# Fixed-size expert tiles in a fused scan, layernorm and MoE kernel: expert table moved to the vector engine, high-part cast moved to the scalar engine, weight-load semaphores and norm reduction rescheduled

A Trainium2 kernel in raw Bass, reviewed for correctness before it was run.

## The reference

~~~python
import numpy as np
import jax
import jax.numpy as jnp
def _softmax(x, axis=-1):
    return jax.nn.softmax(x, axis=axis)
def _gelu(x):
    return jax.nn.gelu(x, approximate=True)
def _silu(x):
    return jax.nn.silu(x)
def _sigmoid(x):
    return jax.nn.sigmoid(x)
def _layernorm(x, axis=-1, eps=1e-05):
    m = jnp.mean(x, axis=axis, keepdims=True)
    v = jnp.var(x, axis=axis, keepdims=True)
    return (x - m) / jnp.sqrt(v + eps)
def _scatter_add(tgt, idx, src, axis=0):
    return tgt.at[idx].add(src)
def _segment_sum(src, seg, n):
    return jax.ops.segment_sum(src, seg, n)
kernel_name = 'mk_seq_postln_d1_jaxref_r4_8f288c'
def setup_inputs(seed: int=0):
    np.random.seed(seed)
    _w = jnp.asarray
    def _L0_attn_setup():
        import jax, jax.numpy as jnp
        import numpy as np
        B, T, D = (8, 1024, 256)
        def _ssm_scan(a_bc, bx):
            def combine(e1, e2):
                a1, u1 = e1
                a2, u2 = e2
                return (a1 * a2, a2 * u1 + u2)
            _, y = jax.lax.associative_scan(combine, (a_bc, bx), axis=1)
            return y
        key = jax.random.key(seed)
        k_x, k_a, k_b, k_w, k_bo = jax.random.split(key, 5)
        x = jax.random.normal(k_x, (B, T, D), dtype=jnp.float32)
        a = jax.random.normal(k_a, (D,), dtype=jnp.float32) * 0.5
        b = jax.random.normal(k_b, (D,), dtype=jnp.float32)
        w_out = jax.random.normal(k_w, (D, D), dtype=jnp.float32) * (1.0 / np.sqrt(D))
        b_out = jax.random.normal(k_bo, (D,), dtype=jnp.float32) * 0.01
        return {'x': x, 'a': a, 'b': b, 'w_out': w_out, 'b_out': b_out}
    _L0_attn_in = _L0_attn_setup()
    def _L0_ffn_setup():
        import jax, jax.numpy as jnp
        import numpy as np
        N_EXPERTS = 8
        TOP_K = 2
        key = jax.random.key(seed)
        k1, k2, k3, k4 = jax.random.split(key, 4)
        B, T, C, H, E = (2, 512, 256, 1024, N_EXPERTS)
        x = jax.random.normal(k1, (B, T, C), dtype=jnp.float32)
        router_w = jax.random.normal(k2, (E, C), dtype=jnp.float32) * 0.02
        w1 = jax.random.normal(k3, (E, C, H), dtype=jnp.float32) * (1.0 / np.sqrt(C))
        w2 = jax.random.normal(k4, (E, H, C), dtype=jnp.float32) * (1.0 / np.sqrt(H))
        return {'x': x, 'router_w': router_w, 'w1': w1, 'w2': w2}
    _L0_ffn_in = _L0_ffn_setup()
    _d = {'L0_attn_x': _L0_attn_in['x'], 'L0_attn_a': _L0_attn_in['a'], 'L0_attn_b': _L0_attn_in['b'], 'L0_attn_w_out': _L0_attn_in['w_out'], 'L0_attn_b_out': _L0_attn_in['b_out'], 'L0_ffn_router_w': _L0_ffn_in['router_w'], 'L0_ffn_w1': _L0_ffn_in['w1'], 'L0_ffn_w2': _L0_ffn_in['w2']}
    _x0 = _d['L0_attn_x']
    _d['L0_attn_x'] = jax.random.normal(jax.random.fold_in(jax.random.key(seed), 1), (8, 512, 256), dtype=_x0.dtype)
    del _x0
    return _d
def reference(L0_attn_x, L0_attn_a, L0_attn_b, L0_attn_w_out, L0_attn_b_out, L0_ffn_router_w, L0_ffn_w1, L0_ffn_w2):
    def _L0_attn_ref(x, a, b, w_out, b_out):
        import jax, jax.numpy as jnp
        import numpy as np
        B, T, D = (8, 1024, 256)
        def _ssm_scan(a_bc, bx):
            def combine(e1, e2):
                a1, u1 = e1
                a2, u2 = e2
                return (a1 * a2, a2 * u1 + u2)
            _, y = jax.lax.associative_scan(combine, (a_bc, bx), axis=1)
            return y
        ah = jnp.tanh(a)
        bx = b * x
        a_bc = jnp.broadcast_to(ah, x.shape)
        y = _ssm_scan(a_bc, bx)
        return jnp.einsum('btd,ed->bte', y, w_out) + b_out
    def _L0_ffn_ref(x, router_w, w1, w2):
        import jax, jax.numpy as jnp
        import numpy as np
        N_EXPERTS = 8
        TOP_K = 2
        B, T, C = x.shape
        E = N_EXPERTS
        xf = x.reshape(-1, C)
        logits = jnp.einsum('nc,ec->ne', xf, router_w)
        probs = jax.nn.softmax(logits, axis=-1)
        top_w, top_i = jax.lax.top_k(probs, TOP_K)
        top_w = top_w / jnp.sum(top_w, axis=-1, keepdims=True)
        comb = jnp.einsum('nk,nke->ne', top_w, jax.nn.one_hot(top_i, E, dtype=xf.dtype))
        h = jax.nn.gelu(jnp.einsum('nc,ech->enh', xf, w1), approximate=False)
        y = jnp.einsum('enh,ehc->enc', h, w2)
        out = jnp.einsum('ne,enc->nc', comb, y)
        return out.reshape(B, T, C)
    x = L0_attn_x
    x = _layernorm(x + _L0_attn_ref(x, L0_attn_a, L0_attn_b, L0_attn_w_out, L0_attn_b_out), axis=-1)
    x = _layernorm(x + _L0_ffn_ref(x, L0_ffn_router_w, L0_ffn_w1, L0_ffn_w2), axis=-1)
    return x
_drawn_inputs = setup_inputs
def setup_inputs(seed=0):
    import zlib
    import numpy as np
    out = dict(_drawn_inputs(seed))
    spreads = {}
    factors = {}
    for name, (base, spread) in spreads.items():
        noise = np.random.default_rng([zlib.crc32(name.encode()), seed]).standard_normal(out[name].shape)
        drawn = base * np.exp(spread * noise) if base else spread * noise
        out[name] = jnp.asarray(drawn.astype(out[name].dtype))
    for name, factor in factors.items():
        out[name] = (out[name] * factor).astype(out[name].dtype)
    return out
~~~

## The kernel before

This version passed the check below.

Parts that the change does not touch are left out, as marked.

~~~python
from contextlib import ExitStack
import concourse.bass as bass
from concourse import mybir
F32 = mybir.dt.float32
F16 = mybir.dt.float16
BF16 = mybir.dt.bfloat16
I32 = mybir.dt.int32
U32 = mybir.dt.uint32
ALU = mybir.AluOpType
ACT = mybir.ActivationFunctionType
AX = mybir.AxisListType
P = 128
EPS = 1e-5
XS = 2048.0
S_TOP = 16384.0
def later(c, ring=2):
    return not isinstance(c, int) or c >= ring
def skewed(eng, n, stages, first=0, unroll=2):
    looped = [s for s in stages if s[0] is not None]
    deepest = max(lag for lag, _ in looped)
    lo = max(deepest + 2, first)
    lo += -lo % unroll
# ... lines 23 to 37 left out
def build(nc, x, a, b, w_out, b_out, router_w, w1, w2, out, xh_rows, xs_rows, w_rows):
    B, S, D = x.shape
    E, _, H = w1.shape
    N = B * S
    NT = N // P
    DC = D // P
    HC = H // P
    K = 2
    CT = 2
    CH = CT * P
    NCH = N // CH
    RING = 4
    SUB = 2
    SL = SUB * P
    NJ = (K * N - E) // SL + E
    NQ = NJ * SUB
    FT = 4
    NF = NT // FT
    NH = NT // 2 * K
    WE = DC * H
# ... lines 58 to 64 left out
    with ExitStack() as ctx:
        def sb(name, shape, dt):
            return ctx.enter_context(nc.sbuf_tensor(name, shape, dt))
        def sem(name):
            return ctx.enter_context(nc.semaphore(name))
        def pair(name, n=2):
            return [sem(f"{name}{u}") for u in range(n)]
        bank = [ctx.enter_context(nc.psum_tensor(f"bank{i}", [P, 512], F32)) for i in range(8)]
# ... lines 73 to 135 left out
        uny = sb("uny", [P, 1], F32)
        def rt(name, shape=(P, NT, E), dt=F32):
            return sb(name, list(shape), dt)
        ex, pr = rt("ex"), rt("pr")
# ... lines 140 to 143 left out
        both = rt("both", (P, E, NT), F16)
        ptot, incl, slot = rt("ptot", (P, E, NT)), rt("incl", (P, E, NT)), rt("slot", (P, E, NT))
        cnt, nt, endt, base = rt("cnt", (P, E)), rt("nt", (P, E)), rt("endt", (P, E)), rt("base", (P, E))
        sl = rt("sl", (P, K, NT))
        sli, slr_i, slj_i = (rt(n, (P, K, NT), I32) for n in ("sli", "slr_i", "slj_i"))
        slr, slj = rt("slr", (P, NT * K), F16), rt("slj", (P, NT * K), F16)
        first = rt("first", (P, E))
        full_to = rt("full_to", (1, E))
        past, begun, beyond = (rt(n, (1, NJ, E)) for n in ("past", "begun", "beyond"))
        expert = rt("expert", (1, NJ + 1), I32)
        whole = rt("whole", (1, NJ + 1), I32)
        v0, vs, va, vneg, vk = (rt(n, (P, NQ)) for n in ("v0", "vs", "va", "vneg", "vk"))
        tok = rt("tok", (P, NQ))
        idx = rt("idx", (P, 3, NQ), U32)
        wabT = rt("wabT", (K * NT, P))
        taken[0] = 0
        row1h = parts([P, NH], F16)
# ... lines 161 to 200 left out
        lo_done = sem("lo_done")
        xh_stored = pair("xh_stored", RING)
        xs_stored = pair("xs_stored", RING)
        t2_done = sem("t2_done")
        xsT_done = sem("xsT_done")
        logit_done = sem("logit_done")
        w_loaded = pair("w_loaded")
        sq_done = sem("sq_done")
        sqa_done = sem("sqa_done")
        top_done = sem("top_done")
        scales_ready = sem("scales_ready")
        whi_done = sem("whi_done")
        w_ready = sem("w_ready")
# ... lines 214 to 216 left out
        both_ready = sem("both_ready")
        rank_done = sem("rank_done")
        onehot_ready = sem("onehot_ready")
        onehot_used = sem("onehot_used")
        place_done = sem("place_done")
        route_ready = sem("route_ready")
        tiles_ready = sem("tiles_ready")
        tables_ready = sem("tables_ready")
        ix_ready = sem("ix_ready")
        iw_ready = sem("iw_ready")
        iy_ready = sem("iy_ready")
        wsl_loaded = pair("wsl_loaded")
        wabT_done = sem("wabT_done")
        wab_ready = sem("wab_ready")
# ... lines 231 to 234 left out
        xgT_done = sem("xgT_done")
        xgT_ready = sem("xgT_ready")
        up_done = sem("up_done")
        gelu_done = sem("gelu_done")
        hh_done = sem("hh_done")
        h_ready = sem("h_ready")
        down_done = pair("down_done")
        ys_ready = sem("ys_ready")
        y_added = sem("y_added")
        f_loaded = pair("f_loaded")
        f_stat = sem("f_stat")
        f_mv = sem("f_mv")
        f_std = sem("f_std")
# ... lines 248 to 250 left out
        f_stored = pair("f_stored")
        def apart(eng, semaphore, value):
            eng.wait_ge(semaphore, value)
            eng.sem_inc(passed, 1)
# ... lines 255 to 257 left out
        def _(sp):
            def load_x(c, u, quarter):
                if later(c, RING):
                    sp.wait_ge(xT_done, c - 3)
                    apart(sp, xpb_done, c - 3)
                sp.dma_start(xin[u], x_c[bass.ds(c, 1)].rearrange("a p k d -> (a p) k d")
                             ).then_inc(x_loaded[u], 16)
            def load_matrix(m, e):
                if later(e, 1):
                    apart(sp, w_loaded[m], 16 * e)
                place = wbuf[m][:, bass.ds(e + 1, 1), :].rearrange("p a (c n) -> p (a c) n", c=w_c[m].shape[2])
                sp.dma_start(place, w_c[m][bass.ds(e, 1)].rearrange("a p c n -> (a p) c n")
                             ).then_inc(w_loaded[m], 16)
            def load_w1(c, u, quarter):
                if u % 2 == 0:
                    load_matrix(0, quarter * 2 + u // 2)
            skewed(sp, NCH, [(0, load_x), (4, load_w1)], unroll=RING)
            for e in range(E // 2):
                load_matrix(1, e)
            sp.wait_ge(xT_done, NCH)
            sp.wait_ge(xpb_done, NCH)
            load_matrix(1, 4)
            sp.wait_ge(add_done, NCH)
            load_matrix(1, 5)
            sp.wait_ge(t2_done, NCH)
            sp.wait_ge(lo_done, NCH)
            for r in range(RING):
                sp.wait_ge(xs_stored[r], 16 * (NCH // RING))
            load_matrix(1, 6)
            for r in range(RING):
                sp.wait_ge(xh_stored[r], 16 * (NCH // RING))
            load_matrix(1, 7)
            sp.wait_ge(wabT_ready, 1)
            sp.dma_start(w_rows.rearrange("(n p) o -> n (p o)", p=P), wabT[:, :]).then_inc(w_stored, 16)
            def load_f(c, u, half):
                if later(c):
                    apart(sp, f_loaded[u], 16 * half)
                sp.dma_start(rf[:, bass.ds(c * FT, FT), :], xs_f[bass.ds(c, 1)].rearrange("a p k n -> (a p) k n")
                             ).then_inc(f_loaded[u], 16)
            def store_f(c, u, half):
                apart(sp, f_out, c + 1)
                if later(c):
                    apart(sp, f_stored[u], 16 * half)
                sp.dma_start(out_f[bass.ds(c, 1)].rearrange("a p k d -> (a p) k d"),
                             of[:, bass.ds(c * FT, FT), :]).then_inc(f_stored[u], 16)
            sp.wait_ge(y_added, 16 * NQ)
            skewed(sp, NF, [(0, load_f)])
            skewed(sp, NF, [(0, store_f)])
            for u in range(2):
                sp.wait_ge(f_stored[u], 16 * (NF // 2))
        @block.gpsimd
        def _(pool):
            made = [0]
            def fill(ins):
                made[0] += 1
                ins.then_inc(iota_made, 1)
                pool.wait_ge(iota_made, made[0])
            nc.gpsimd.memset(ones_ch, 1.0)
            nc.gpsimd.memset(eps1[:, :], EPS / XS ** 2)
# ... lines 317 to 333 left out
            nc.gpsimd.memset(one_e[:, :], 1.0).then_inc(consts_made, 1)
            def residual(c, u, quarter):
                pool.wait_ge(x_loaded[u], 16 * (quarter + 1))
                if later(c, RING):
                    pool.wait_ge(add_done, c - 3)
                nc.gpsimd.tensor_tensor(xpb[u], xin[u], bout, ALU.add).then_inc(xpb_done, 1)
            def low_part(c, u, quarter):
                pool.wait_ge(hi_done, c + 1)
                nc.gpsimd.tensor_tensor(xhl[u][:, :, D:2 * D], xs[u], xhl[u][:, :, 0:D], ALU.subtract
                                        ).then_inc(lo_done, 1)
            pool.wait_ge(small_loaded, 16 * 6)
            skewed(pool, NCH, [(0, residual), (3, low_part)], unroll=RING)
            loose = dict(allow_small_or_imprecise_dtypes=True)
            nc.gpsimd.iota(iota_r, pattern=[[1, P], [0, NH]], base=0, channel_multiplier=0, **loose
                           ).then_inc(consts_made, 1)
            pool.wait_ge(tiles_ready, 1)
            def to_tiles(v):
                return v[0:1, :].unsqueeze(1).to_broadcast([1, NJ, E])
            nc.gpsimd.tensor_scalar(full_to[:, :], cnt[0:1, :], 1.0 / SL, None, ALU.mult)
            nc.gpsimd.tensor_tensor(past[:, :, :], iota_j[0:1, :, :], to_tiles(endt), ALU.subtract)
            fill(nc.gpsimd.tensor_tensor(begun[:, :, :], iota_j[0:1, :, :], to_tiles(first), ALU.subtract))
            nc.gpsimd.tensor_scalar(past[:, :, :], past[:, :, :], 0.0, None, ALU.is_ge)
            nc.gpsimd.tensor_scalar(begun[:, :, :], begun[:, :, :], 0.0, None, ALU.is_ge)
            fill(nc.gpsimd.tensor_tensor(full_to[:, :], full_to[:, :], first[0:1, :], ALU.add))
            fill(nc.gpsimd.tensor_tensor(beyond[:, :, :], to_tiles(full_to), iota_j[0:1, :, :], ALU.subtract))
            fill(nc.gpsimd.tensor_scalar(beyond[:, :, :], beyond[:, :, :], 0.5, None, ALU.is_gt))
            fill(nc.gpsimd.tensor_tensor(begun[:, :, :], begun[:, :, :], beyond[:, :, :], ALU.mult))
            for e in range(1, E):
                for v in (past, begun):
                    last = nc.gpsimd.tensor_tensor(v[:, :, 0], v[:, :, 0], v[:, :, e], ALU.add)
                fill(last)
            nc.gpsimd.tensor_scalar(expert[:, 0:NJ], past[:, :, 0], float(E - 1), None, ALU.min)
            nc.gpsimd.tensor_copy(whole[:, 0:NJ], begun[:, :, 0]).then_inc(tables_ready, 1)
            pool.wait_ge(sqa_done, 1)
            nc.gpsimd.partition_all_reduce(sqa[:, :], sqm[:, :], P, bass.bass_isa.ReduceOp.max
                                           ).then_inc(sqa_done, 1)
            def column(idxs, kind, j, copied):
                nc.gpsimd.tensor_copy(idxs[:, :], idx[:, kind, bass.ds(j * SUB, SUB)]).then_inc(copied, 1)
                apart(pool, copied, j + 1)
            def gather(j, u, half):
                if later(j):
                    apart(pool, xg_loaded[u], 32 * half)
# ... lines 376 to 378 left out
                for q in range(SUB):
                    nc.gpsimd.indirect_dma_start(
                        out=xg[u][:, q, :], out_offset=None, in_=xh_rows,
                        in_offset=bass.IndirectOffsetOnAxis(ap=ix[u][:, q:q + 1], axis=0)
                        ).then_inc(xg_loaded[u], 16)
            def gather_w(j, u, half):
                if isinstance(j, int) and j == 0:
                    pool.wait_ge(w_stored, 16)
                if later(j):
                    apart(pool, wsl_loaded[u], 32 * half)
# ... lines 389 to 391 left out
                for q in range(SUB):
                    nc.gpsimd.indirect_dma_start(
                        out=wsl[u][:, q:q + 1], out_offset=None, in_=w_rows,
                        in_offset=bass.IndirectOffsetOnAxis(ap=iw[u][:, q:q + 1], axis=0)
                        ).then_inc(wsl_loaded[u], 16)
            def scatter(j, u, half):
                if not isinstance(j, int) or j >= 1:
                    apart(pool, y_added, 32 * j)
                column(iy[u], 2, j, iy_ready)
                apart(pool, ys_ready, SUB * (j + 1))
                for q in range(SUB):
                    nc.gpsimd.indirect_dma_start(
                        out=xs_rows, out_offset=bass.IndirectOffsetOnAxis(ap=iy[u][:, q:q + 1], axis=0),
                        in_=ys[u][:, q, :], in_offset=None, compute_op=ALU.add).then_inc(y_added, 16)
            for r in range(RING):
                pool.wait_ge(xh_stored[r], 16 * (NCH // RING))
                pool.wait_ge(xs_stored[r], 16 * (NCH // RING))
            pool.wait_ge(route_ready, 1)
            pool.wait_ge(dump_ready, 16)
            skewed(pool, NJ, [(0, gather), (3, scatter), (1, gather_w)])
        @block.tensor
        def _(pe):
# ... lines 414 to 464 left out
            pe.matmul(bank[5][:, 0:E * NT], before16[:, :], both_v, start=True, stop=True)
            pe.matmul(bank[4][:, 0:E * NT], ones16[:, :], both_v, start=True, stop=True).then_inc(rank_done, 1)
            for h in range(2):
                pe.wait_ge(onehot_ready, h + 1)
# ... lines 469 to 473 left out
            pe.transpose(bank[2][0:K * NT, 0:P], wab[:, :, :].rearrange("p k t -> p (k t)"), ident[:, :]
                         ).then_inc(wabT_done, 1)
            def transpose_g(j, u, half):
                pe.wait_ge(xg_loaded[u], 32 * (half + 1))
                if later(j):
                    pe.wait_ge(xgT_ready, j - 1)
                t16 = bank[4 + u][:, :].bitcast(F16)
                for q in range(2 * DC):
                    for k in range(SUB):
                        last = pe.transpose(t16[:, q * SL + k * P:q * SL + (k + 1) * P],
                                            xg[u][:, k, q * P:(q + 1) * P], ident16[:, :])
                last.then_inc(xgT_done, 1)
            def up_slots(u, e, n):
                for hc in range(HC):
                    o = bank[hc // 2][:, (hc % 2) * SL:(hc % 2) * SL + n]
                    for dc in range(DC):
                        x_hi, x_lo = xgT[u][:, dc, 0:n], xgT[u][:, DC + dc, 0:n]
                        w_hi = w16(0, e, dc * H + hc * P, P)
                        w_lo = w16(0, e, WE + dc * H + hc * P, P)
                        pe.matmul(o, w_hi, x_hi, start=(dc == 0), stop=False)
                        pe.matmul(o, w_hi, x_lo, start=False, stop=False)
                        last = pe.matmul(o, w_lo, x_hi, start=False, stop=(dc == DC - 1))
                    if hc % 2 == 1:
                        last.then_inc(up_done, 1)
            def tile_expert(j):
                return pe.value_load(expert[0:1, bass.ds(j, 1)], min_val=0, max_val=E - 1)
            def tile_whole(j):
                return pe.value_load(whole[0:1, bass.ds(j, 1)], min_val=0, max_val=1)
            def up(j, u, half):
                e, both_halves = tile_expert(j), tile_whole(j)
                pe.wait_ge(w_ready, e * 2 + 2)
                if not isinstance(j, int) or j >= 1:
                    pe.wait_ge(gelu_done, 4 * j)
                pe.wait_ge(xgT_ready, j + 1)
                with pe.If(both_halves > 0):
                    up_slots(u, e, SL)
                with pe.Else():
                    up_slots(u, e, P)
            def down_half(u, e, q):
                for hc in range(HC):
                    w_hi = w16(1, e, hc * D, D)
                    w_lo = w16(1, e, WE + hc * D, D)
                    c = slice(q * P, (q + 1) * P)
                    o = bank[6 + q][:, 0:D]
                    pe.matmul(o, hh[u][:, hc, c], w_hi, start=(hc == 0), stop=False)
                    pe.matmul(o, hh[u][:, hc, c], w_lo, start=False, stop=False)
                    last = pe.matmul(o, hl[u][:, hc, c], w_hi, start=False, stop=(hc == HC - 1))
                last.then_inc(down_done[q], 1)
            def down(j, u, half):
                e, both_halves = tile_expert(j), tile_whole(j)
                if not isinstance(j, int) or j >= 1:
                    pe.wait_ge(ys_ready, SUB * j)
                pe.wait_ge(h_ready, 4 * j + 4)
                down_half(u, e, 0)
                with pe.If(both_halves > 0):
                    down_half(u, e, 1)
                with pe.Else():
                    pe.sem_inc(down_done[1], 1)
            pe.wait_ge(tables_ready, 1)
            pe.wait_ge(route_ready, 1)
            skewed(pe, NJ, [(0, transpose_g), (1, up), (2, down)])
        @block.scalar
        def _(act):
            def square(m, e, before):
                act.wait_ge(w_loaded[m], 16 * (e + 1))
                act.wait_ge(sq_done, before)
                act.activation(junk[:, :], wbuf[m][:, bass.ds(e + 1, 1), :].rearrange("p a n -> p (a n)"),
                               ACT.Square, accum_out=sq[:, m, bass.ds(e, 1)]).then_inc(sq_done, 1)
            def square_w1(c, u, quarter):
                if u % 2 == 0:
                    e = quarter * 2 + u // 2
                    square(0, e, e)
            def scale_b(c, r, quarter):
                u = r % 2
                act.wait_ge(xT_done, c + 1)
                if later(c):
                    act.wait_ge(scan_done, c - 1)
                for dc in range(DC):
                    last = act.activation(bx[u][:, dc, :], bank[u][:, dc * CH:(dc + 1) * CH], ACT.Copy,
                                          scale=ab[:, 1, dc:dc + 1])
                last.then_inc(bx_done, 1)
            def deviation(c, r, quarter):
                u = r % 2
                act.wait_ge(mv_done, c + 1)
                if later(c):
                    act.wait_ge(rstd_done, c - 1)
                act.activation(std[u][:, :], mv[u][:, :, 1], ACT.Sqrt, bias=eps1[:, 0:1], scale=XS ** -2
                               ).then_inc(std_done, 1)
            def store_x(c, u, quarter):
                act.wait_ge(norm_done, c + 1)
                act.dma_start(xs_c[bass.ds(c, 1)].rearrange("a p k n -> (a p) k n"), xs[u]
                              ).then_inc(xs_stored[u], 16)
                act.wait_ge(hi_done, c + 1)
                act.wait_ge(lo_done, c + 1)
                act.dma_start(xh_c[bass.ds(c, 1)].rearrange("a p k n -> (a p) k n"), xhl[u]
                              ).then_inc(xh_stored[u], 16)
            def copy_xsT(c, r, quarter):
                u = r % 2
                act.wait_ge(t2_done, c + 1)
                if later(c):
                    act.wait_ge(logit_done, c - 1)
                act.activation(xsT[u], bank[4 + u][:, :], ACT.Copy).then_inc(xsT_done, 1)
            with nc.allow_non_contiguous_dma(reason="two vectors, one element a partition"):
                act.dma_start(ab[:, 0, :], a.rearrange("(c p) -> p c", p=P)).then_inc(small_loaded, 16)
# ... lines 578 to 582 left out
            act.wait_ge(small_loaded, 16 * 6)
            act.dma_start(xs_rows[N:N + SL, :].rearrange("(k p) n -> p k n", p=P), bout).then_inc(dump_ready, 16)
            act.activation(th[:, :], ab[:, 0, :], ACT.Tanh).then_inc(th_ready, 1)
            act.wait_ge(param_T, 1)
            act.activation(rwT[:, :, :].rearrange("p c e -> p (c e)"), bank[6][:, 0:DC * E], ACT.Copy)
            act.activation(woT[:, :, :].rearrange("p c e -> p (c e)"), bank[7][:, :], ACT.Copy
                           ).then_inc(param_ready, 1)
            act.wait_ge(consts_made, 1)
            skewed(act, NCH, [(3, deviation), (0, scale_b), (5, square_w1), (4, copy_xsT), (5, store_x)], unroll=RING)
            act.wait_ge(ex_in, 1)
            act.activation(ex[:, :, :], ex[:, :, :], ACT.Exp, scale=1.0 / XS).then_inc(ex_out, 1)
            for e in range(E):
                square(1, e, E + e)
            act.wait_ge(sqa_done, 2)
            act.activation(top[:, :], sqa[:, :], ACT.Sqrt).then_inc(top_done, 1)
            act.wait_ge(scales_ready, 1)
            act.wait_ge(dump_ready, 16)
            def split_high(e):
                for m in range(2):
                    if e:
                        act.wait_ge(w_ready, 2 * (e - 1) + m + 1)
                    act.activation(w16(m, e, 0, WE), wbuf[m][:, e + 1, :], ACT.Copy, scale=ws[:, m:m + 1]
                                   ).then_inc(whi_done, 1)
            split_high(0)
            def gelu(j, u, half):
                for q in range(4):
                    act.wait_ge(up_done, 4 * j + q + 1)
                    if not isinstance(j, int) or j >= 1:
                        act.wait_ge(h_ready, 4 * (j - 1) + q + 1)
                    act.activation(g[:, q, :], bank[q][:, :], ACT.Gelu, scale=unz[:, 0:1]
                                   ).then_inc(gelu_done, 1)
            def copy_y(j, u, half):
                act.wait_ge(wsl_loaded[u], 32 * (half + 1))
                if later(j):
                    act.wait_ge(y_added, 32 * (j - 1))
                for q in range(SUB):
                    act.wait_ge(down_done[q], j + 1)
                    act.activation(ys[u][:, q, :], bank[6 + q][:, 0:D], ACT.Copy, scale=wsl[u][:, q:q + 1]
                                   ).then_inc(ys_ready, 1)
            split_high(1)
            skewed(act, NJ, [(0, gelu), (None, lambda s: split_high(s + 2)), (1, copy_y)], first=E - 2)
            def f_deviation(c, u, half):
                act.wait_ge(f_mv, c + 1)
                if later(c):
                    act.wait_ge(f_rstd, c - 1)
                act.activation(fstd[u][:, :], fmv[u][:, :, 1], ACT.Sqrt, bias=eps2[:, 0:1]).then_inc(f_std, 1)
            def f_apply(c, u, half):
                apart(act, f_shift, c + 1)
                for k in range(FT):
# ... lines 632 to 637 left out
        def _(dve):
            def scan(c, r, quarter):
                u = r % 2
                dve.wait_ge(bx_done, c + 1)
# ... lines 642 to 649 left out
                last.then_inc(scan_done, 1)
            def add(c, r, quarter):
                u = r % 2
                dve.wait_ge(proj_done, c + 1)
                dve.wait_ge(xpb_done, c + 1)
                dve.tensor_tensor(res[u][:, :, :].rearrange("p k d -> p (k d)"), bank[2 + u][:, :],
                                  xpb[r][:, :, :].rearrange("p k d -> p (k d)"), ALU.add).then_inc(add_done, 1)
            def statistics(c, r, quarter):
                u = r % 2
                dve.wait_ge(add_done, c + 1)
# ... lines 660 to 665 left out
                last.then_inc(mv_done, 1)
            def normalise(c, r, quarter):
                u = r % 2
                dve.wait_ge(std_done, c + 1)
                dve.reciprocal(rstd[u][:, :], std[u][:, :]).then_inc(rstd_done, 1)
                if later(c, RING):
                    dve.wait_ge(xs_stored[r], 16 * quarter)
                    dve.wait_ge(t2_done, c - 3)
                    dve.wait_ge(lo_done, c - 3)
                dve.wait_ge(rstd_done, c + 1)
                for k in range(CT):
                    last = dve.tensor_scalar(xs[r][:, k, :], res[u][:, k, :], mv[u][:, k, 0:1],
                                             rstd[u][:, k:k + 1], ALU.subtract, ALU.mult)
                last.then_inc(norm_done, 1)
            def high_part(c, u, quarter):
                dve.wait_ge(norm_done, c + 1)
                if later(c, RING):
                    dve.wait_ge(xh_stored[u], 16 * quarter)
                dve.tensor_copy(xhl[u][:, :, 0:D], xs[u]).then_inc(hi_done, 1)
            dve.wait_ge(th_ready, 1)
            dve.wait_ge(consts_made, 1)
            for dc in range(DC):
                last = dve.tensor_scalar(decay[:, dc, :], ones_ch, th[:, dc:dc + 1], None, ALU.mult)
            last.then_inc(decay_ready, 1)
            dve.wait_ge(decay_ready, 1)
            skewed(dve, NCH, [(1, scan), (3, normalise), (3, high_part), (2, add), (2, statistics)], unroll=RING)
            step = [0]
            def link(ins):
                step[0] += 1
                ins.then_inc(dve_step, 1)
                dve.wait_ge(dve_step, step[0])
            def over_e(v):
# ... lines 698 to 700 left out
            def te(v):
                return v[:, :, :].rearrange("p e t -> p t e")
            dve.wait_ge(logit_done, NCH)
            dve.wait_ge(consts_made, 2)
            lg = bank[6][:, 0:NT * E].rearrange("p (t e) -> p t e", e=E)
            link(dve.tensor_reduce(mx[:, :], lg, AX.X, ALU.max))
            dve.tensor_tensor(ex[:, :, :], lg, over_e(mx), ALU.subtract).then_inc(ex_in, 1)
            dve.wait_ge(ex_out, 1)
            link(dve.tensor_reduce(sm[:, :], ex[:, :, :], AX.X, ALU.add))
# ... lines 710 to 722 left out
            link(dve.tensor_tensor(oh2[:, :, :], rev[:, :, :], over_e(k1), ALU.is_equal))
            dve.tensor_tensor(te(both), oh1[:, :, :], oh2[:, :, :], ALU.add).then_inc(both_ready, 1)
            dve.wait_ge(rank_done, 1)
            link(dve.tensor_copy(ptot[:, :, :].rearrange("p e t -> p (e t)"), bank[4][:, 0:E * NT]))
# ... lines 727 to 732 left out
            link(dve.tensor_tensor(few, tile_k[:, :, :], cnt[:, :].unsqueeze(2).to_broadcast([P, E, NT // 2]),
                                   ALU.is_lt))
            link(dve.tensor_reduce(nt[:, :], few, AX.X, ALU.add))
            link(dve.tensor_scalar(nt[:, :], nt[:, :], 1.0, None, ALU.max))
            link(dve.tensor_tensor_scan(out=endt[:, :], data0=one_e[:, :], data1=nt[:, :], initial=0.0,
                                        op0=ALU.mult, op1=ALU.add))
            dve.tensor_tensor(first[:, :], endt[:, :], nt[:, :], ALU.subtract).then_inc(tiles_ready, 1)
            dve.wait_ge(tiles_ready, 1)
            link(dve.tensor_scalar(base[:, :], first[:, :], float(SL), None, ALU.mult))
            link(dve.tensor_tensor(incl[:, :, :], incl[:, :, :], ptot[:, :, :], ALU.subtract))
            link(dve.tensor_tensor(incl[:, :, :], incl[:, :, :], over_t(base), ALU.add))
            link(dve.tensor_tensor(slot[:, :, :].rearrange("p e t -> p (e t)"), bank[5][:, 0:E * NT],
                                   incl[:, :, :].rearrange("p e t -> p (e t)"), ALU.add))
            dve.tensor_tensor(eq[:, :, :], oh1[:, :, :], te(slot), ALU.mult)
            link(dve.tensor_tensor(ex[:, :, :], oh2[:, :, :], te(slot), ALU.mult))
            dve.tensor_reduce(sl[:, 0, :], eq[:, :, :], AX.X, ALU.add)
            link(dve.tensor_reduce(sl[:, 1, :], ex[:, :, :], AX.X, ALU.add))
            link(dve.tensor_copy(sli[:, :, :], sl[:, :, :]))
            dve.tensor_scalar(slr_i[:, :, :], sli[:, :, :], P - 1, None, ALU.bitwise_and)
            link(dve.tensor_scalar(slj_i[:, :, :], sli[:, :, :], 7, None, ALU.logical_shift_right))
            tk = "p (t k) -> p k t"
            dve.tensor_copy(slr[:, :].rearrange(tk, k=K), slr_i[:, :, :])
            link(dve.tensor_copy(slj[:, :].rearrange(tk, k=K), slj_i[:, :, :]))
            dve.wait_ge(sq_done, 2 * E)
            dve.tensor_reduce(sqm[:, :], sq[:, :, :], AX.X, ALU.max).then_inc(sqa_done, 1)
            dve.wait_ge(consts_made, 3)
            for h in range(2):
                def over(v, n):
                    return v.unsqueeze(1).to_broadcast([P, n, NH])
                link(dve.tensor_tensor(col1h[h], iota_r[:, 0:NQ, :], over(slj[:, h * NH:(h + 1) * NH], NQ),
                                       ALU.is_equal))
                dve.tensor_tensor(col1h[h], col1h[h], over(code[:, h, :], NQ), ALU.mult)
                dve.tensor_tensor(row1h[h], iota_r, over(slr[:, h * NH:(h + 1) * NH], P), ALU.is_equal
                                  ).then_inc(onehot_ready, 1)
            dve.wait_ge(top_done, 1)
            link(dve.tensor_scalar(top[:, :], top[:, :], 2.0 ** -40, None, ALU.max))
            link(dve.tensor_scalar(pow2[:, :].bitcast(I32), top[:, :].bitcast(I32), 0x7F800000, None,
                                   ALU.bitwise_and))
            link(dve.reciprocal(ipow2[:, :], pow2[:, :]))
            link(dve.tensor_scalar(ws[:, :], ipow2[:, :], S_TOP, None, ALU.mult))
            dve.tensor_scalar(unz[:, :], pow2[:, 0:1], 1.0 / (S_TOP * XS), None, ALU.mult)
            link(dve.tensor_scalar(hs[:, :], ipow2[:, 0:1], S_TOP / 256, None, ALU.mult))
            dve.scalar_tensor_tensor(out=uny[:, :], in0=pow2[:, 0:1], scalar=256 * XS / S_TOP ** 2,
                                     in1=pow2[:, 1:2], op0=ALU.mult, op1=ALU.mult).then_inc(scales_ready, 1)
            link(dve.tensor_tensor(sm[:, :], p1[:, :], p2[:, :], ALU.add))
            link(dve.reciprocal(rs[:, :], sm[:, :]))
            link(dve.tensor_scalar(rs[:, :], rs[:, :], uny[:, 0:1], None, ALU.mult))
            dve.tensor_tensor(wab[:, 0, :], p1[:, :], rs[:, :], ALU.mult)
            dve.tensor_tensor(wab[:, 1, :], p2[:, :], rs[:, :], ALU.mult).then_inc(wab_ready, 1)
            dve.wait_ge(wabT_done, 1)
            dve.tensor_copy(wabT[:, :], bank[2][0:K * NT, 0:P]).then_inc(wabT_ready, 1)
            def split_low(e):
                for m in range(2):
                    dve.wait_ge(whi_done, 2 * e + m + 1)
                    dve.scalar_tensor_tensor(out=w16(m, e, WE, WE), in0=wbuf[m][:, e + 1, :],
                                             scalar=ws[:, m:m + 1], in1=w16(m, e, 0, WE),
                                             op0=ALU.mult, op1=ALU.subtract).then_inc(w_ready, 1)
            dve.wait_ge(onehot_used, 1)
            link(dve.tensor_copy(v0[:, :], bank[0][:, 0:NQ]))
# ... lines 792 to 801 left out
            dve.tensor_tensor(idx[:, 1, :], tok[:, :], vk[:, :], ALU.add)
            dve.tensor_tensor(idx[:, 2, :], tok[:, :], v0[:, :], ALU.add).then_inc(route_ready, 1)
            split_low(0)
            def columns(j, u, half):
                dve.wait_ge(xgT_done, j + 1)
                if later(j):
                    dve.wait_ge(up_done, 4 * (j - 1))
                dve.tensor_copy(xgT[u].rearrange("p q s -> p (q s)"), bank[4 + u][:, :].bitcast(F16)
                                ).then_inc(xgT_ready, 1)
            def split(j, u, half):
                if later(j):
                    for q in range(SUB):
                        dve.wait_ge(down_done[q], j - 1)
                for q in range(4):
                    hi = hh[u][:, 2 * q:2 * q + 2, :].rearrange("p c s -> p (c s)")
                    lo = hl[u][:, 2 * q:2 * q + 2, :].rearrange("p c s -> p (c s)")
                    dve.wait_ge(gelu_done, 4 * j + q + 1)
                    dve.tensor_scalar(hi, g[:, q, :], hs[:, 0:1], None, ALU.mult).then_inc(hh_done, 1)
                    dve.wait_ge(hh_done, 4 * j + q + 1)
                    dve.scalar_tensor_tensor(out=lo, in0=g[:, q, :], scalar=hs[:, 0:1], in1=hi,
                                             op0=ALU.mult, op1=ALU.subtract).then_inc(h_ready, 1)
            skewed(dve, NJ, [(0, columns), (1, split), (None, lambda s: split_low(s + 1))], first=E - 1)
            def f_statistics(c, u, half):
                apart(dve, f_loaded[u], 16 * (half + 1))
                if later(c):
# ... lines 827 to 834 left out
                last.then_inc(f_mv, 1)
            def f_scale(c, u, half):
                dve.wait_ge(f_std, c + 1)
                if later(c):
# ... lines 839 to 841 left out
                dve.scalar_tensor_tensor(out=fshift[u][:, :], in0=fmv[u][:, :, 0], scalar=-1.0,
                                         in1=frstd[u][:, :], op0=ALU.mult, op1=ALU.mult).then_inc(f_shift, 1)
            skewed(dve, NF, [(0, f_statistics), (1, f_scale)])
_INS = ["L0_attn_x", "L0_attn_a", "L0_attn_b", "L0_attn_w_out", "L0_attn_b_out", "L0_ffn_router_w", "L0_ffn_w1",
        "L0_ffn_w2"]
def kernel(**inputs):
# ... lines 848 to 852 left out
    for name in _INS:
        v = np.ascontiguousarray(inputs[name])
        arrays[name] = v
        args.append(nc.dram_tensor(name, v.shape, mybir.dt.from_np(v.dtype), kind="ExternalInput").ap())
    B, S, D = inputs["L0_attn_x"].shape
    args.append(nc.dram_tensor("out", (B, S, D), F32, kind="ExternalOutput").ap())
    args.append(nc.dram_tensor("xh_rows", (B * S, 2 * D), F16, kind="Internal").ap())
    args.append(nc.dram_tensor("xs_rows", (B * S + 256, D), F32, kind="Internal").ap())
    args.append(nc.dram_tensor("w_rows", (2 * B * S, 1), F32, kind="Internal").ap())
# ... lines 862 to 865 left out
~~~

## The change

The version drops the half-tile shortcut, so `up` and `down` always run all 256 slots, and `down` starts on each quarter of the hidden layer as soon as `h_ready` reports it. The tile-to-expert table becomes three vector instructions instead of a long GpSimd chain. The fp16 high part moves from the vector to the scalar engine, with GpSimd's low part one trip later. The w2 loads alternate between two semaphores so that two can be in flight, and the weight-norm reduction moves behind the first one-hot build.

~~~diff
--- before.py
+++ after.py
@@ -146,13 +146,11 @@
         cnt, nt, endt, base = rt("cnt", (P, E)), rt("nt", (P, E)), rt("endt", (P, E)), rt("base", (P, E))
         sl = rt("sl", (P, K, NT))
         sli, slr_i, slj_i = (rt(n, (P, K, NT), I32) for n in ("sli", "slr_i", "slj_i"))
         slr, slj = rt("slr", (P, NT * K), F16), rt("slj", (P, NT * K), F16)
-        first = rt("first", (P, E))
-        full_to = rt("full_to", (1, E))
-        past, begun, beyond = (rt(n, (1, NJ, E)) for n in ("past", "begun", "beyond"))
+        past = rt("past", (1, NJ, E))
+        expf = rt("expf", (1, NJ))
         expert = rt("expert", (1, NJ + 1), I32)
-        whole = rt("whole", (1, NJ + 1), I32)
         v0, vs, va, vneg, vk = (rt(n, (P, NQ)) for n in ("v0", "vs", "va", "vneg", "vk"))
         tok = rt("tok", (P, NQ))
         idx = rt("idx", (P, 3, NQ), U32)
         wabT = rt("wabT", (K * NT, P))
@@ -203,9 +201,10 @@
         xs_stored = pair("xs_stored", RING)
         t2_done = sem("t2_done")
         xsT_done = sem("xsT_done")
         logit_done = sem("logit_done")
-        w_loaded = pair("w_loaded")
+        w1_loaded = sem("w1_loaded")
+        w2_loaded = pair("w2_loaded")
         sq_done = sem("sq_done")
         sqa_done = sem("sqa_done")
         top_done = sem("top_done")
         scales_ready = sem("scales_ready")
@@ -219,10 +218,8 @@
         onehot_ready = sem("onehot_ready")
         onehot_used = sem("onehot_used")
         place_done = sem("place_done")
         route_ready = sem("route_ready")
-        tiles_ready = sem("tiles_ready")
-        tables_ready = sem("tables_ready")
         ix_ready = sem("ix_ready")
         iw_ready = sem("iw_ready")
         iy_ready = sem("iy_ready")
         wsl_loaded = pair("wsl_loaded")
@@ -237,9 +234,9 @@
         up_done = sem("up_done")
         gelu_done = sem("gelu_done")
         hh_done = sem("hh_done")
         h_ready = sem("h_ready")
-        down_done = pair("down_done")
+        down_done = sem("down_done")
         ys_ready = sem("ys_ready")
         y_added = sem("y_added")
         f_loaded = pair("f_loaded")
         f_stat = sem("f_stat")
@@ -261,33 +258,38 @@
                     sp.wait_ge(xT_done, c - 3)
                     apart(sp, xpb_done, c - 3)
                 sp.dma_start(xin[u], x_c[bass.ds(c, 1)].rearrange("a p k d -> (a p) k d")
                              ).then_inc(x_loaded[u], 16)
-            def load_matrix(m, e):
-                if later(e, 1):
-                    apart(sp, w_loaded[m], 16 * e)
+            def load_matrix(m, e, loaded):
                 place = wbuf[m][:, bass.ds(e + 1, 1), :].rearrange("p a (c n) -> p (a c) n", c=w_c[m].shape[2])
                 sp.dma_start(place, w_c[m][bass.ds(e, 1)].rearrange("a p c n -> (a p) c n")
-                             ).then_inc(w_loaded[m], 16)
+                             ).then_inc(loaded, 16)
             def load_w1(c, u, quarter):
                 if u % 2 == 0:
-                    load_matrix(0, quarter * 2 + u // 2)
+                    e = quarter * 2 + u // 2
+                    if later(e, 1):
+                        apart(sp, w1_loaded, 16 * e)
+                    load_matrix(0, e, w1_loaded)
+            def load_w2(e):
+                if e >= 2:
+                    sp.wait_ge(w2_loaded[e % 2], 16 * (e // 2))
+                load_matrix(1, e, w2_loaded[e % 2])
             skewed(sp, NCH, [(0, load_x), (4, load_w1)], unroll=RING)
             for e in range(E // 2):
-                load_matrix(1, e)
+                load_w2(e)
             sp.wait_ge(xT_done, NCH)
             sp.wait_ge(xpb_done, NCH)
-            load_matrix(1, 4)
+            load_w2(4)
             sp.wait_ge(add_done, NCH)
-            load_matrix(1, 5)
+            load_w2(5)
             sp.wait_ge(t2_done, NCH)
             sp.wait_ge(lo_done, NCH)
             for r in range(RING):
                 sp.wait_ge(xs_stored[r], 16 * (NCH // RING))
-            load_matrix(1, 6)
+            load_w2(6)
             for r in range(RING):
                 sp.wait_ge(xh_stored[r], 16 * (NCH // RING))
-            load_matrix(1, 7)
+            load_w2(7)
             sp.wait_ge(wabT_ready, 1)
             sp.dma_start(w_rows.rearrange("(n p) o -> n (p o)", p=P), wabT[:, :]).then_inc(w_stored, 16)
             def load_f(c, u, half):
                 if later(c):
@@ -341,30 +343,12 @@
                 pool.wait_ge(hi_done, c + 1)
                 nc.gpsimd.tensor_tensor(xhl[u][:, :, D:2 * D], xs[u], xhl[u][:, :, 0:D], ALU.subtract
                                         ).then_inc(lo_done, 1)
             pool.wait_ge(small_loaded, 16 * 6)
-            skewed(pool, NCH, [(0, residual), (3, low_part)], unroll=RING)
+            skewed(pool, NCH, [(0, residual), (4, low_part)], unroll=RING)
             loose = dict(allow_small_or_imprecise_dtypes=True)
             nc.gpsimd.iota(iota_r, pattern=[[1, P], [0, NH]], base=0, channel_multiplier=0, **loose
                            ).then_inc(consts_made, 1)
-            pool.wait_ge(tiles_ready, 1)
-            def to_tiles(v):
-                return v[0:1, :].unsqueeze(1).to_broadcast([1, NJ, E])
-            nc.gpsimd.tensor_scalar(full_to[:, :], cnt[0:1, :], 1.0 / SL, None, ALU.mult)
-            nc.gpsimd.tensor_tensor(past[:, :, :], iota_j[0:1, :, :], to_tiles(endt), ALU.subtract)
-            fill(nc.gpsimd.tensor_tensor(begun[:, :, :], iota_j[0:1, :, :], to_tiles(first), ALU.subtract))
-            nc.gpsimd.tensor_scalar(past[:, :, :], past[:, :, :], 0.0, None, ALU.is_ge)
-            nc.gpsimd.tensor_scalar(begun[:, :, :], begun[:, :, :], 0.0, None, ALU.is_ge)
-            fill(nc.gpsimd.tensor_tensor(full_to[:, :], full_to[:, :], first[0:1, :], ALU.add))
-            fill(nc.gpsimd.tensor_tensor(beyond[:, :, :], to_tiles(full_to), iota_j[0:1, :, :], ALU.subtract))
-            fill(nc.gpsimd.tensor_scalar(beyond[:, :, :], beyond[:, :, :], 0.5, None, ALU.is_gt))
-            fill(nc.gpsimd.tensor_tensor(begun[:, :, :], begun[:, :, :], beyond[:, :, :], ALU.mult))
-            for e in range(1, E):
-                for v in (past, begun):
-                    last = nc.gpsimd.tensor_tensor(v[:, :, 0], v[:, :, 0], v[:, :, e], ALU.add)
-                fill(last)
-            nc.gpsimd.tensor_scalar(expert[:, 0:NJ], past[:, :, 0], float(E - 1), None, ALU.min)
-            nc.gpsimd.tensor_copy(whole[:, 0:NJ], begun[:, :, 0]).then_inc(tables_ready, 1)
             pool.wait_ge(sqa_done, 1)
             nc.gpsimd.partition_all_reduce(sqa[:, :], sqm[:, :], P, bass.bass_isa.ReduceOp.max
                                            ).then_inc(sqa_done, 1)
             def column(idxs, kind, j, copied):
@@ -482,68 +466,54 @@
                     for k in range(SUB):
                         last = pe.transpose(t16[:, q * SL + k * P:q * SL + (k + 1) * P],
                                             xg[u][:, k, q * P:(q + 1) * P], ident16[:, :])
                 last.then_inc(xgT_done, 1)
-            def up_slots(u, e, n):
+            def up(j, u, half):
+                e = pe.value_load(expert[0:1, bass.ds(j, 1)], min_val=0, max_val=E - 1)
+                pe.wait_ge(w_ready, e * 2 + 2)
+                if not isinstance(j, int) or j >= 1:
+                    pe.wait_ge(gelu_done, 4 * j)
+                pe.wait_ge(xgT_ready, j + 1)
                 for hc in range(HC):
-                    o = bank[hc // 2][:, (hc % 2) * SL:(hc % 2) * SL + n]
+                    o = bank[hc // 2][:, (hc % 2) * SL:(hc % 2 + 1) * SL]
                     for dc in range(DC):
-                        x_hi, x_lo = xgT[u][:, dc, 0:n], xgT[u][:, DC + dc, 0:n]
+                        x_hi, x_lo = xgT[u][:, dc, :], xgT[u][:, DC + dc, :]
                         w_hi = w16(0, e, dc * H + hc * P, P)
                         w_lo = w16(0, e, WE + dc * H + hc * P, P)
                         pe.matmul(o, w_hi, x_hi, start=(dc == 0), stop=False)
                         pe.matmul(o, w_hi, x_lo, start=False, stop=False)
                         last = pe.matmul(o, w_lo, x_hi, start=False, stop=(dc == DC - 1))
                     if hc % 2 == 1:
                         last.then_inc(up_done, 1)
-            def tile_expert(j):
-                return pe.value_load(expert[0:1, bass.ds(j, 1)], min_val=0, max_val=E - 1)
-            def tile_whole(j):
-                return pe.value_load(whole[0:1, bass.ds(j, 1)], min_val=0, max_val=1)
-            def up(j, u, half):
-                e, both_halves = tile_expert(j), tile_whole(j)
-                pe.wait_ge(w_ready, e * 2 + 2)
+            def down(j, u, half):
+                e = pe.value_load(expert[0:1, bass.ds(j, 1)], min_val=0, max_val=E - 1)
                 if not isinstance(j, int) or j >= 1:
-                    pe.wait_ge(gelu_done, 4 * j)
-                pe.wait_ge(xgT_ready, j + 1)
-                with pe.If(both_halves > 0):
-                    up_slots(u, e, SL)
-                with pe.Else():
-                    up_slots(u, e, P)
-            def down_half(u, e, q):
+                    pe.wait_ge(ys_ready, SUB * j)
                 for hc in range(HC):
+                    if hc % 2 == 0:
+                        pe.wait_ge(h_ready, 4 * j + hc // 2 + 1)
                     w_hi = w16(1, e, hc * D, D)
                     w_lo = w16(1, e, WE + hc * D, D)
-                    c = slice(q * P, (q + 1) * P)
-                    o = bank[6 + q][:, 0:D]
-                    pe.matmul(o, hh[u][:, hc, c], w_hi, start=(hc == 0), stop=False)
-                    pe.matmul(o, hh[u][:, hc, c], w_lo, start=False, stop=False)
-                    last = pe.matmul(o, hl[u][:, hc, c], w_hi, start=False, stop=(hc == HC - 1))
-                last.then_inc(down_done[q], 1)
-            def down(j, u, half):
-                e, both_halves = tile_expert(j), tile_whole(j)
-                if not isinstance(j, int) or j >= 1:
-                    pe.wait_ge(ys_ready, SUB * j)
-                pe.wait_ge(h_ready, 4 * j + 4)
-                down_half(u, e, 0)
-                with pe.If(both_halves > 0):
-                    down_half(u, e, 1)
-                with pe.Else():
-                    pe.sem_inc(down_done[1], 1)
-            pe.wait_ge(tables_ready, 1)
+                    for q in range(SUB):
+                        c = slice(q * P, (q + 1) * P)
+                        o = bank[6 + q][:, 0:D]
+                        pe.matmul(o, hh[u][:, hc, c], w_hi, start=(hc == 0), stop=False)
+                        pe.matmul(o, hh[u][:, hc, c], w_lo, start=False, stop=False)
+                        last = pe.matmul(o, hl[u][:, hc, c], w_hi, start=False, stop=(hc == HC - 1))
+                last.then_inc(down_done, 1)
             pe.wait_ge(route_ready, 1)
             skewed(pe, NJ, [(0, transpose_g), (1, up), (2, down)])
         @block.scalar
         def _(act):
-            def square(m, e, before):
-                act.wait_ge(w_loaded[m], 16 * (e + 1))
-                act.wait_ge(sq_done, before)
+            def square(m, e, loaded, count):
+                act.wait_ge(loaded, 16 * count)
+                act.wait_ge(sq_done, m * E + e)
                 act.activation(junk[:, :], wbuf[m][:, bass.ds(e + 1, 1), :].rearrange("p a n -> p (a n)"),
                                ACT.Square, accum_out=sq[:, m, bass.ds(e, 1)]).then_inc(sq_done, 1)
             def square_w1(c, u, quarter):
                 if u % 2 == 0:
                     e = quarter * 2 + u // 2
-                    square(0, e, e)
+                    square(0, e, w1_loaded, e + 1)
             def scale_b(c, r, quarter):
                 u = r % 2
                 act.wait_ge(xT_done, c + 1)
                 if later(c):
@@ -558,8 +528,13 @@
                 if later(c):
                     act.wait_ge(rstd_done, c - 1)
                 act.activation(std[u][:, :], mv[u][:, :, 1], ACT.Sqrt, bias=eps1[:, 0:1], scale=XS ** -2
                                ).then_inc(std_done, 1)
+            def high_part(c, u, quarter):
+                act.wait_ge(norm_done, c + 1)
+                if later(c, RING):
+                    act.wait_ge(xh_stored[u], 16 * quarter)
+                act.activation(xhl[u][:, :, 0:D], xs[u], ACT.Copy).then_inc(hi_done, 1)
             def store_x(c, u, quarter):
                 act.wait_ge(norm_done, c + 1)
                 act.dma_start(xs_c[bass.ds(c, 1)].rearrange("a p k n -> (a p) k n"), xs[u]
                               ).then_inc(xs_stored[u], 16)
@@ -587,13 +562,14 @@
             act.activation(rwT[:, :, :].rearrange("p c e -> p (c e)"), bank[6][:, 0:DC * E], ACT.Copy)
             act.activation(woT[:, :, :].rearrange("p c e -> p (c e)"), bank[7][:, :], ACT.Copy
                            ).then_inc(param_ready, 1)
             act.wait_ge(consts_made, 1)
-            skewed(act, NCH, [(3, deviation), (0, scale_b), (5, square_w1), (4, copy_xsT), (5, store_x)], unroll=RING)
+            skewed(act, NCH, [(3, deviation), (0, scale_b), (4, high_part), (4, copy_xsT), (5, store_x), (5, square_w1)], unroll=RING)
+            square(1, 0, w2_loaded[0], 1)
             act.wait_ge(ex_in, 1)
             act.activation(ex[:, :, :], ex[:, :, :], ACT.Exp, scale=1.0 / XS).then_inc(ex_out, 1)
-            for e in range(E):
-                square(1, e, E + e)
+            for e in range(1, E):
+                square(1, e, w2_loaded[e % 2], e // 2 + 1)
             act.wait_ge(sqa_done, 2)
             act.activation(top[:, :], sqa[:, :], ACT.Sqrt).then_inc(top_done, 1)
             act.wait_ge(scales_ready, 1)
             act.wait_ge(dump_ready, 16)
@@ -611,13 +587,13 @@
                         act.wait_ge(h_ready, 4 * (j - 1) + q + 1)
                     act.activation(g[:, q, :], bank[q][:, :], ACT.Gelu, scale=unz[:, 0:1]
                                    ).then_inc(gelu_done, 1)
             def copy_y(j, u, half):
+                act.wait_ge(down_done, j + 1)
                 act.wait_ge(wsl_loaded[u], 32 * (half + 1))
                 if later(j):
                     act.wait_ge(y_added, 32 * (j - 1))
                 for q in range(SUB):
-                    act.wait_ge(down_done[q], j + 1)
                     act.activation(ys[u][:, q, :], bank[6 + q][:, 0:D], ACT.Copy, scale=wsl[u][:, q:q + 1]
                                    ).then_inc(ys_ready, 1)
             split_high(1)
             skewed(act, NJ, [(0, gelu), (None, lambda s: split_high(s + 2)), (1, copy_y)], first=E - 2)
@@ -676,20 +652,15 @@
                 for k in range(CT):
                     last = dve.tensor_scalar(xs[r][:, k, :], res[u][:, k, :], mv[u][:, k, 0:1],
                                              rstd[u][:, k:k + 1], ALU.subtract, ALU.mult)
                 last.then_inc(norm_done, 1)
-            def high_part(c, u, quarter):
-                dve.wait_ge(norm_done, c + 1)
-                if later(c, RING):
-                    dve.wait_ge(xh_stored[u], 16 * quarter)
-                dve.tensor_copy(xhl[u][:, :, 0:D], xs[u]).then_inc(hi_done, 1)
             dve.wait_ge(th_ready, 1)
             dve.wait_ge(consts_made, 1)
             for dc in range(DC):
                 last = dve.tensor_scalar(decay[:, dc, :], ones_ch, th[:, dc:dc + 1], None, ALU.mult)
             last.then_inc(decay_ready, 1)
             dve.wait_ge(decay_ready, 1)
-            skewed(dve, NCH, [(1, scan), (3, normalise), (3, high_part), (2, add), (2, statistics)], unroll=RING)
+            skewed(dve, NCH, [(1, scan), (3, normalise), (2, add), (2, statistics)], unroll=RING)
             step = [0]
             def link(ins):
                 step[0] += 1
                 ins.then_inc(dve_step, 1)
@@ -735,11 +706,10 @@
             link(dve.tensor_reduce(nt[:, :], few, AX.X, ALU.add))
             link(dve.tensor_scalar(nt[:, :], nt[:, :], 1.0, None, ALU.max))
             link(dve.tensor_tensor_scan(out=endt[:, :], data0=one_e[:, :], data1=nt[:, :], initial=0.0,
                                         op0=ALU.mult, op1=ALU.add))
-            dve.tensor_tensor(first[:, :], endt[:, :], nt[:, :], ALU.subtract).then_inc(tiles_ready, 1)
-            dve.wait_ge(tiles_ready, 1)
-            link(dve.tensor_scalar(base[:, :], first[:, :], float(SL), None, ALU.mult))
+            link(dve.tensor_tensor(base[:, :], endt[:, :], nt[:, :], ALU.subtract))
+            link(dve.tensor_scalar(base[:, :], base[:, :], float(SL), None, ALU.mult))
             link(dve.tensor_tensor(incl[:, :, :], incl[:, :, :], ptot[:, :, :], ALU.subtract))
             link(dve.tensor_tensor(incl[:, :, :], incl[:, :, :], over_t(base), ALU.add))
             link(dve.tensor_tensor(slot[:, :, :].rearrange("p e t -> p (e t)"), bank[5][:, 0:E * NT],
                                    incl[:, :, :].rearrange("p e t -> p (e t)"), ALU.add))
@@ -752,10 +722,8 @@
             link(dve.tensor_scalar(slj_i[:, :, :], sli[:, :, :], 7, None, ALU.logical_shift_right))
             tk = "p (t k) -> p k t"
             dve.tensor_copy(slr[:, :].rearrange(tk, k=K), slr_i[:, :, :])
             link(dve.tensor_copy(slj[:, :].rearrange(tk, k=K), slj_i[:, :, :]))
-            dve.wait_ge(sq_done, 2 * E)
-            dve.tensor_reduce(sqm[:, :], sq[:, :, :], AX.X, ALU.max).then_inc(sqa_done, 1)
             dve.wait_ge(consts_made, 3)
             for h in range(2):
                 def over(v, n):
                     return v.unsqueeze(1).to_broadcast([P, n, NH])
@@ -763,8 +731,11 @@
                                        ALU.is_equal))
                 dve.tensor_tensor(col1h[h], col1h[h], over(code[:, h, :], NQ), ALU.mult)
                 dve.tensor_tensor(row1h[h], iota_r, over(slr[:, h * NH:(h + 1) * NH], P), ALU.is_equal
                                   ).then_inc(onehot_ready, 1)
+                if h == 0:
+                    dve.wait_ge(sq_done, 2 * E)
+                    dve.tensor_reduce(sqm[:, :], sq[:, :, :], AX.X, ALU.max).then_inc(sqa_done, 1)
             dve.wait_ge(top_done, 1)
             link(dve.tensor_scalar(top[:, :], top[:, :], 2.0 ** -40, None, ALU.max))
             link(dve.tensor_scalar(pow2[:, :].bitcast(I32), top[:, :].bitcast(I32), 0x7F800000, None,
                                    ALU.bitwise_and))
@@ -778,8 +749,12 @@
             link(dve.reciprocal(rs[:, :], sm[:, :]))
             link(dve.tensor_scalar(rs[:, :], rs[:, :], uny[:, 0:1], None, ALU.mult))
             dve.tensor_tensor(wab[:, 0, :], p1[:, :], rs[:, :], ALU.mult)
             dve.tensor_tensor(wab[:, 1, :], p2[:, :], rs[:, :], ALU.mult).then_inc(wab_ready, 1)
+            link(dve.tensor_tensor(past[:, :, :], iota_j[0:1, :, :],
+                                   endt[0:1, :].unsqueeze(1).to_broadcast([1, NJ, E]), ALU.is_ge))
+            link(dve.tensor_reduce(expf[:, :], past[:, :, :], AX.X, ALU.add))
+            dve.tensor_scalar(expert[:, 0:NJ], expf[:, :], float(E - 1), None, ALU.min)
             dve.wait_ge(wabT_done, 1)
             dve.tensor_copy(wabT[:, :], bank[2][0:K * NT, 0:P]).then_inc(wabT_ready, 1)
             def split_low(e):
                 for m in range(2):
@@ -809,10 +784,9 @@
                 dve.tensor_copy(xgT[u].rearrange("p q s -> p (q s)"), bank[4 + u][:, :].bitcast(F16)
                                 ).then_inc(xgT_ready, 1)
             def split(j, u, half):
                 if later(j):
-                    for q in range(SUB):
-                        dve.wait_ge(down_done[q], j - 1)
+                    dve.wait_ge(down_done, j - 1)
                 for q in range(4):
                     hi = hh[u][:, 2 * q:2 * q + 2, :].rearrange("p c s -> p (c s)")
                     lo = hl[u][:, 2 * q:2 * q + 2, :].rearrange("p c s -> p (c s)")
                     dve.wait_ge(gelu_done, 4 * j + q + 1)
~~~

## The check

The check is the build for the chip, then a run in the instruction-level simulator with its race detector on. The run must end, and the outputs must be finite and agree with the reference within bounds. The ways it can end:

A. it passes
B. a data race: two accesses to the same memory (SBUF, PSUM or DRAM) that nothing orders, a PSUM bank conflict among them
C. a semaphore race: a wait that different increments can meet, or an increment or clear that is not ordered with a wait and can change what the wait sees
D. deadlock or hang: instructions wait on each other for ever, whether the build finds the cycle, the simulator stops, or the run times out
E. NaN or inf turns up in an output or on the way
F. wrong values: finite, but they differ from the reference by more than the check allows
G. a read of memory that was never written or still holds another tile's data, or an access out of bounds
H. the build refuses the kernel: no space, an operand or instruction that the hardware rules do not allow, or a check of the builder such as low-precision accumulation
I. the chip stops the program with an error

## The review, before the run

Sizes: N=4096, NCH=16, RING=4, E=8, NJ=39, NQ=78.

**xs and xhl rings, with `high_part` now on ACT.**
- `high_part(c)` waits `norm_done >= c+1` and, from c=4, `xh_stored[u] >= 16*quarter`, which is the store of c-4.
- The next writer of `xs[r]` is `normalise(c+4)`. Its `xs_stored` wait does not cover ACT's read, because the xs DMA does not wait for `hi_done`. It also waits `lo_done`, and `low_part(c)` waited `hi_done >= c+1`, so the read is ordered.
- GpSimd sees the DVE write through `hi_done`, since ACT waited `norm_done` first.
- The load over xs waits `lo_done` for 16, which also covers ACT's reads.

**DVE after losing its `norm_done` wait.** `high_part` used to make DVE wait for `normalise`. `add(c)` now overwrites `res[u]`, last read by `normalise(c-2)`, with no direct wait. Between them DVE issues `add(c-1)` and `statistics(c-1)` waits `add_done >= c`. In-order completion therefore retires `normalise(c-2)`. The same wait covers `mv` and `rstd`.

**Cycles in phase one.**
- ACT step s runs `high_part(s-4)`, which needs `normalise(s-4)`. `copy_xsT(s-4)` in that step already depended on it through t2. The other wait is for the store of s-8, issued at step s-3.
- `store_x(s-5)` needs `low_part(s-5)` at pool step s-1, fed by ACT step s-1.
- `normalise(c)` needs `low_part(c-4)` at pool step c. `residual(c)` ahead of it needs `add(c-4)` and the load of x for c. No cycle.
- GpSimd's loop start stays at 8 (6 rounded up to 8), so a lag-4 stage enters at c=4, where `later(c, RING)` is right.

**Weight semaphores.**
- `load_w2(e)` waits `w2_loaded[e%2] >= 16*(e//2)`, so each semaphore has one load in flight.
- ACT waits 16*(e//2+1): e=2 needs 32 and e=7 needs 64, matching the increments.
- `w1_loaded` keeps its chain. `sq_done` is awaited at m*E+e, so w2 starts at 8, after eight w1 squares.
- `square(1, 0, ...)` before `ex_in` depends only on SP's post-loop load.

**Norm chain.** DVE waits `sq_done` 16 after `onehot_ready` 1, then gives `sqa_done` 1. GpSimd raises it to 2, ACT gives `top_done`, and DVE reads that after h=1. No cycle.

**Expert table.** `past`, `expf` and `expert` are separated by `link`. `iota_j` precedes the `consts_made` increments that DVE awaited. The last write carries no increment, but `route_ready` comes from a later DVE instruction and PE waits it before `value_load`. The comparison equals the old subtract and `is_ge`. Counts up to 8 are clamped to 7 and are exact in int32. Only entries 0..38 are read.

**FFN.**
- `down_done` rises once per tile, on the final q=1 matmul, and PE completes in order. `copy_y` waits j+1. `split` waits j-1 before reusing `hh[u]` and `hl[u]`.
- `h_ready` at 4j+hc//2+1 matches chunks 2q and 2q+1.
- Two accumulation groups are open together, but in banks 6 and 7. The Trainium skill's page "PSUM — Partial Sum Buffer" makes the clear by the first matmul local to a bank, so neither loses its sums.
- `ys_ready >= 2j` protects both banks from the next tile. Bank 2's `wabT` read precedes `route_ready`.
- Both halves were already gathered and transposed, so full compute reads no new unwritten data.

**Numerics.** Values near 2048*5.5 = 11264 fit fp16. The low part subtracts the stored high part, so a rounding difference on ACT is absorbed.

**Least trusted place.** `row1h[0]` and `col1h[0]` are now written before `dve.wait_ge(sq_done, 2 * E)`, while ACT still squares w2 into `junk`. `row1h` is carved after `taken[0] = 0`, so it shares memory with something. If that were `junk`, the old wait was load-bearing. The visible use `junk[:, :]` looks like a tensor of its own, and xs, xhl and the weight slots are ruled out by the w2 loads. The carving lines are not shown, so some risk stays. A smaller one is that `0 + e`, with a loop value, must build.

Chances: A 0.76, B 0.10, C 0.03, D 0.04, E 0.01, F 0.02, G 0.01, H 0.03, I 0.00.

Forecast: A.

## The result

The version passed the check.

## Why

The pass shows that the run ended, that no race was reported and that the values agreed. No run with a wait left out is shown, so the reasons below come from the code. No run of a broken variant is shown.

**The cast on ACT.** `high_part` waits `norm_done >= c + 1`, so it reads finished `xs`. The next writer of that slot, `normalise` of c + 4, waits `dve.wait_ge(lo_done, c - 3)`, which is `lo_done >= c + 1` for trip c. `low_part` of c itself waited `pool.wait_ge(hi_done, c + 1)`, so ACT's read is over. The `xs_stored` wait does not cover the read, since it follows a store that waits only `norm_done`. The `std_done` wait covers it too if in-order completion on ACT is counted, since `deviation` of c + 4 stands behind `high_part` of c there. The other direction, `xhl[u]` reuse, is held by `act.wait_ge(xh_stored[u], 16 * quarter)`.

**DVE without its own cast.** DVE step s runs `normalise(s-3)`, `add(s-2)`, `statistics(s-2)`. `add(c)` overwrites the `res[u]` that `normalise(c-2)` read one step earlier. Between them `statistics(c-1)` waits `add_done >= c`. That increment comes from an instruction behind `normalise(c-2)` on the same engine, so in-order completion retires the read.

**Two w2 loads in flight.** Each parity has its own semaphore, and `sp.wait_ge(w2_loaded[e % 2], 16 * (e // 2))` leaves one load outstanding per semaphore. ACT waits `16 * (e // 2 + 1)`: 16 for e = 0 and 1, 32 for e = 2, 64 for e = 7. One shared semaphore with two loads in flight would let parts of both loads make up a count. The Trainium skill's "DMA: Bandwidth & Descriptors" page describes that early pass.

**Expert table.** `link` orders `past` before `expf` and `expf` before `expert`. The last write has no increment. It stands before the DVE instruction that raises `route_ready`, which PE awaits before any `value_load`. Moving the write behind that increment would leave PE reading an unordered table. `ALU.is_ge` gives the same zeros and ones as the old subtract and compare, and the sum is at most 8, clamped to 7.

**Down projection.** `down_done` rises once per tile, on the last matmul, which writes bank 7. PE completes in order, so both banks are finished when `copy_y` sees j + 1. The interleaved groups use `bank[6 + q]`, so neither start clears the other's bits. Putting both groups in one bank would have lost partial sums. The wait for `4 * j + hc // 2 + 1` is met once chunks 2q and 2q + 1 of `hh` and `hl`, with q = hc // 2, are written.

**Norm reduction.** DVE waits `sq_done` 16 after the first one-hot. ACT's w2 squares wait for loads, earlier squares and `ex_in`, which DVE raised earlier, and the loads wait on phase-one work, so no cycle forms through `sqa_done` and `top_done`.

**Not settled.** The carving of `row1h` and `col1h` is left out. `row1h[0]` and `col1h[0]` are now written while w2 squares may still write `junk`. The clean race report fits separate memory, but no printed line proves it. The line that makes `iota_j` is also left out.

## On a chip

A simulator pass leaves speed open, so whether the reordering saves time is not shown. The FIFO order of ACT and DVE on which several orderings rest is stated on the Trainium skill's "PSUM — Partial Sum Buffer" page, but no chip run of this kernel is shown.

## The review in hindsight

The review forecast A and that was right. The deciding step was following each removed or moved wait to the one that still covers the same access. It took `high_part`'s read through `hi_done` and `lo_done` to `normalise`, and the lost `norm_done` wait on DVE through `add_done` in `statistics`. The w2 counts were worked with numbers, and the `h_ready` formula was matched to its chunks.

One real flaw is that "`iota_j` precedes the `consts_made` increments that DVE awaited" is stated as a fact, though the line that writes `iota_j` is left out. It should have been marked as an assumption, as the review did for `row1h` and `junk`. That second doubt was well placed: the moved `sq_done` wait is the change whose safety depends most on lines not printed.

## What to carry to other kernels

When work moves to another engine, list every buffer it reads or writes and find, for each next writer, a semaphore chain that passes through the new engine's completion. When a wait is deleted or moved later, ask what else it ordered by accident, including reuse on the same engine and memory shared between phases. When DMAs that are awaited one at a time are allowed to overlap, give each one in flight its own semaphore and recompute every waiter's count.
